# A change to a kernel

A Trainium2 kernel in raw Bass. Each change is traced through the code before it is run; then its result is given, and at the end why.

## The inputs

From the reference program:

~~~python
kernel_name = 'mk_early_fusion_d4_tok_img256_r4_1fc1f6'
~~~

The reference program's inputs, by name, type and shape:

~~~text
x: float32 [8, 3, 96, 96]
txt: float32 [8, 128, 64]
L0_tok_W: float32 [64, 768]
L0_tok_b: float32 [64]
L0_attn_in_proj_w: float32 [256, 64]
L0_attn_in_proj_b: float32 [256]
L0_attn_conv_w: float32 [128, 4]
L0_attn_conv_b: float32 [128]
L0_attn_x_proj_w: float32 [48, 128]
L0_attn_dt_proj_w: float32 [128, 16]
L0_attn_dt_proj_b: float32 [128]
L0_attn_A_log: float32 [128, 16]
L0_attn_D_ssm: float32 [128]
L0_attn_out_proj_w: float32 [64, 128]
L0_attn_out_proj_b: float32 [64]
L0_attn_ln1_g: float32 [64]
L0_attn_ln1_b: float32 [64]
L0_attn_fc1_w: float32 [256, 64]
L0_attn_fc1_b: float32 [256]
L0_attn_fc2_w: float32 [64, 256]
L0_attn_fc2_b: float32 [64]
L0_attn_ln2_g: float32 [64]
L0_attn_ln2_b: float32 [64]
L0_ffn_W1: float32 [64, 256]
L0_ffn_b1: float32 [256]
L0_ffn_Wg: float32 [256, 8]
L0_ffn_bg: float32 [8]
L0_ffn_Wd: float32 [8, 256, 64]
L0_ffn_bd: float32 [8, 64]
L1_attn_Wks: float32 [8, 64, 32]
L1_attn_Wqs: float32 [8, 64, 32]
L1_attn_Wvs: float32 [8, 64, 64]
L1_attn_Wo: float32 [8, 64, 64]
L1_ffn_hl_w: float32 [4, 16, 64]
L1_ffn_hl_b: float32 [4, 16]
L1_ffn_wq: float32 [4, 4, 16, 16]
L1_ffn_wk: float32 [4, 16, 16]
L1_ffn_wv: float32 [4, 16, 16]
L1_ffn_gate_w: float32 [4, 4, 64]
L1_ffn_gate_b: float32 [4, 4]
L1_ffn_ln_g: float32 [16]
L1_ffn_ln_b: float32 [16]
L1_ffn_fc1_w: float32 [16, 16]
L1_ffn_fc1_b: float32 [16]
L1_ffn_fc2_w: float32 [16, 16]
L1_ffn_fc2_b: float32 [16]
L1_ffn_fnorm_g: float32 [16]
L1_ffn_fnorm_b: float32 [16]
L1_ffn_fgate_w: float32 [4, 64]
L2_attn_w_qkv: float32 [1536, 64]
L2_attn_w_out: float32 [64, 512]
L2_attn_b_out: float32 [64]
L2_ffn_ln1_w: float32 [64]
L2_ffn_ln2_w: float32 [64]
L2_ffn_wq: float32 [64, 64]
L2_ffn_wk: float32 [32, 64]
L2_ffn_wv: float32 [32, 64]
L2_ffn_wo: float32 [64, 64]
L2_ffn_router_w: float32 [8, 64]
L2_ffn_w1: float32 [8, 170, 64]
L2_ffn_w2: float32 [8, 64, 170]
L2_ffn_w3: float32 [8, 170, 64]
L3_attn_Wq: float32 [64, 512]
L3_attn_bq: float32 [512]
L3_attn_Wk: float32 [64, 512]
L3_attn_bk: float32 [512]
L3_attn_Wv: float32 [64, 512]
L3_attn_bv: float32 [512]
L3_attn_Wo: float32 [512, 64]
L3_attn_bo: float32 [64]
L3_ffn_gamma: float32 [64]
L3_ffn_beta: float32 [64]
L3_ffn_Wr: float32 [64, 8]
L3_ffn_br: float32 [8]
L3_ffn_W1: float32 [8, 64, 128]
L3_ffn_b1: float32 [8, 128]
L3_ffn_W2: float32 [8, 128, 64]
L3_ffn_b2: float32 [8, 64]
~~~

## The kernel

This version passes the check below. Parts that the changes do not touch are left out, as marked.

~~~python
import math
from contextlib import ExitStack
import numpy as np
import concourse.bass as bass
from concourse import mybir
F32 = mybir.dt.float32
BF16 = mybir.dt.bfloat16
I32 = mybir.dt.int32
U32 = mybir.dt.uint32
ALU = mybir.AluOpType
ACT = mybir.ActivationFunctionType
X = mybir.AxisListType.X
# ... lines 13 to 17 left out
SEQ = N_IMG + N_TXT
TP = SEQ // 2
D = 64
G = 2
U = 2 * G
COLS = G * SEQ
GROUPS = 2
# ... lines 25 to 30 left out
BANK = 512
# ... lines 32 to 45 left out
def allocate(nc, ctx, w):
    def sb(name, shape, dt=F32):
        return ctx.enter_context(nc.sbuf_tensor(name, shape, dt))
    w.banks = ctx.enter_context(nc.psum_tensor("banks", [128, 8, BANK], F32))
    w.psum = [w.banks[:, i, :] for i in range(8)]
    NT = GROUPS * U
# ... lines 52 to 133 left out
def load_weights(nc, d, w, loaded_p):
    with ExitStack() as ctx:
        def sb(name, shape, dt=F32):
            return ctx.enter_context(nc.sbuf_tensor(name, shape, dt))
# ... lines 138 to 290 left out
        for n in range(4):
            at = slice(16 * n, 16 * n + 16)
# ... lines 293 to 336 left out
        def _(pe):
# ... lines 338 to 355 left out
            for c in range(GRID // 2):
                rows = slice(32 * c, 32 * c + 32)
# ... lines 358 to 369 left out
            for i, (vT, wo) in enumerate(((a1_WvT, a1_Wo), (a3_WvT, a3_Wo))):
                rows = vT.shape[2]
                for hd in range(8):
                    at = slice(64 * (hd % 2), 64 * (hd % 2) + 64)
# ... lines 374 to 430 left out
        def _(act):
# ... lines 432 to 434 left out
            act.activation(a_pos[:, :], w.A[:, :], ACT.Exp).then_inc(decay_exp, 1)
# ... lines 436 to 482 left out
        last = pe.transpose(w.psum[bank][0:f, u * TP:(u + 1) * TP], src[:, u, :], w.ident[0:TP, 0:TP])
    return last
def tok(nc, d, w, p):
    NB = G * GROUPS
# ... lines 487 to 502 left out
def mamba(nc, d, w):
    Q = NST * GROUPS
    with ExitStack() as ctx:
        def sb(name, shape, dt=F32):
            return ctx.enter_context(nc.sbuf_tensor(name, shape, dt))
# ... lines 508 to 511 left out
        NT = GROUPS * U
# ... lines 513 to 539 left out
        b_ps, c_ps, decay_ready, drive_ready, scanned, prod_ready, y_sum = map(
            sem, ("b_ps", "c_ps", "decay_ready", "drive_ready", "scanned", "prod_ready", "y_sum"))
# ... lines 542 to 545 left out
        ps = w.psum
# ... lines 547 to 554 left out
        def _(pe):
# ... lines 556 to 573 left out
            def spread(q):
                n, g = q // GROUPS, q % GROUPS
                if q >= 3:
                    pe.wait_ge(drive_ready, q - 2)
                    pe.wait_ge(prod_ready, q - 2)
# ... lines 579 to 587 left out
            for q in range(Q):
                n, g = q // GROUPS, q % GROUPS
                pe.wait_ge(prod_ready, q + 1)
# ... lines 591 to 618 left out
        def _(act):
            act.preload_act_table(ACT.Tanh)
            for g in range(GROUPS):
                act.wait_ge(turned, g + 1)
                act.activation(w.xT[0:D, g, :], ps[g][0:D, 0:COLS], ACT.Copy).then_inc(xT_ready, 1)
            for g in range(GROUPS):
                act.wait_ge(xz_ps, 2 * g + 1)
                act.activation(xi_pad[:, g, :, DCONV - 1:], ps[2 + 2 * g][:, 0:COLS].rearrange("p (b t) -> p b t", b=G),
                               ACT.Copy).then_inc(pad_ready, 1)
# ... lines 628 to 633 left out
            for g in range(GROUPS):
                act.wait_ge(bcd_ps, g + 1)
                act.activation(dt_low[:, g, :], ps[6 + g][0:DTR, 0:COLS], ACT.Copy).then_inc(low_ready, 1)
            act.preload_act_table_set("natural_log_exp_and_others")
            for g in range(GROUPS):
                act.wait_ge(dt_ps, g + 1)
                a_step.did(act.activation(expo[:, g, :], ps[2 + g][:, 0:COLS], ACT.Abs, bias=w.dt_b[:, 0:1]))
                act.activation(rest[:, g, :], ps[2 + g][:, 0:COLS], ACT.Relu, bias=w.dt_b[:, 0:1]).then_inc(soft_ready, 1)
# ... lines 642 to 644 left out
            for g in range(GROUPS):
                wait_back(a_step, act, GROUPS - 1 - g)
                act.activation(expo[:, g, :], expo[:, g, :], ACT.Ln, bias=1.0).then_inc(soft_ready, 1)
            act.wait_ge(zero_ready, 2)
            for q in range(Q):
# ... lines 650 to 654 left out
                act.activation(decay[:, q % 4, :, 1:], dt[:, g, :].rearrange("p (b t) -> p b t", b=G)[:, :, 1:],
                               ACT.Exp, scale=w.A[:, n:n + 1]).then_inc(decay_ready, 1)
            for g in range(GROUPS):
                act.wait_ge(y_turned, g + 1)
                act.activation(w.xT[0:D, g, :], ps[4 + g][0:D, 0:COLS], ACT.Copy).then_inc(yT_ready, 1)
# ... lines 660 to 669 left out
        def _(dve):
# ... lines 671 to 729 left out
            for q in range(Q + 2):
# ... lines 731 to 737 left out
                if 1 <= q <= Q:
# ... lines 739 to 741 left out
                    if s >= 3:
                        dve.wait_ge(prod_ready, s - 2)
# ... lines 744 to 746 left out
                if q >= 2:
# ... lines 748 to 752 left out
                    dve.tensor_tensor(prod[:, s % 3, :], ps[5 + s % 3][:, 0:COLS],
                                      state[:, s % 3, :, :].rearrange("p b t -> p (b t)"), ALU.mult
                                      ).then_inc(prod_ready, 1)
# ... lines 756 to 783 left out
def layer_memory(nc, ctx, layer):
    sems = []
    def sb(name, shape, dt=F32):
        return ctx.enter_context(nc.sbuf_tensor(f"{layer}_{name}", shape, dt))
# ... lines 788 to 805 left out
def combine(dve, w, steps, gates, prod, y_ps, y_read, summed, banks):
    NT = GROUPS * U
# ... lines 808 to 822 left out
def ffn0(nc, d, w):
    NT = GROUPS * U
    with ExitStack() as ctx:
# ... lines 826 to 828 left out
        best, code_max, total = sb("best", [TP, NT]), sb("code_max", [TP, NT]), sb("total", [TP, NT])
# ... lines 830 to 833 left out
        h_ps, hid_ready, logit_ps, z_ready, ex_ready, y_ps, y_read, summed = sem(
            "h_ps", "hid_ready", "logit_ps", "z_ready", "ex_ready", "y_ps", "y_read", "summed")
        block = ctx.enter_context(nc.Block())
        ps = w.psum
# ... lines 838 to 870 left out
        def _(act):
            act.preload_act_table(ACT.Gelu)
            for g in range(GROUPS):
                act.wait_ge(turned, g + 1)
                act.activation(w.xT[0:D, g, :], ps[g][0:D, 0:COLS], ACT.Copy).then_inc(xT_ready, 1)
# ... lines 876 to 879 left out
            for g in range(GROUPS):
                act.wait_ge(z_ready, g + 1)
                act.activation(tiles(ex, g), tiles(z, g), ACT.Exp).then_inc(ex_ready, 1)
        @block.vector
        def _(dve):
# ... lines 885 to 889 left out
            for g in range(GROUPS):
                wait_back(v_step, dve, GROUPS - 1 - g)
                logits = ps[g][0:TP, 0:U * 8].rearrange("p (u e) -> p u e", u=U)
                dve.tensor_tensor(tiles(z, g), logits, wide(best[:, g * U:(g + 1) * U], 8), ALU.subtract
                                  ).then_inc(z_ready, 1)
            dve.wait_ge(z_ready, GROUPS)
# ... lines 896 to 914 left out
def ffn3(nc, d, w):
    NT = GROUPS * U
    with ExitStack() as ctx:
# ... lines 918 to 920 left out
        best, code_max, total = sb("best", [TP, NT]), sb("code_max", [TP, NT]), sb("total", [TP, NT])
# ... lines 922 to 925 left out
        h_ps, hid_ready, logit_ps, z_ready, ex_ready, y_ps, y_read, summed = sem(
            "h_ps", "hid_ready", "logit_ps", "z_ready", "ex_ready", "y_ps", "y_read", "summed")
        block = ctx.enter_context(nc.Block())
        ps = w.psum
# ... lines 930 to 964 left out
        def _(act):
            act.preload_act_table(ACT.Gelu)
            for g in range(GROUPS):
                act.wait_ge(turned, g + 1)
                act.activation(w.xT[0:D, g, :], ps[g][0:D, 0:COLS], ACT.Identity, bias=w.f3_b[:, 0:1],
                               scale=w.f3_g[:, 0:1]).then_inc(xT_ready, 1)
# ... lines 971 to 974 left out
            for g in range(GROUPS):
                act.wait_ge(z_ready, g + 1)
                act.activation(tiles(ex, g), tiles(z, g), ACT.Exp).then_inc(ex_ready, 1)
        @block.vector
        def _(dve):
# ... lines 980 to 987 left out
            for g in range(GROUPS):
                wait_back(v_step, dve, GROUPS - 1 - g)
                logits = ps[g][0:TP, 0:U * 8].rearrange("p (u e) -> p u e", u=U)
                dve.tensor_tensor(tiles(z, g), logits, wide(best[:, g * U:(g + 1) * U], 8), ALU.subtract
                                  ).then_inc(z_ready, 1)
            dve.wait_ge(z_ready, GROUPS)
# ... lines 994 to 1033 left out
def attn1(nc, d, w):
    NT, NB = GROUPS * U, G * GROUPS
    W3 = 3 * TP
    with ExitStack() as ctx:
# ... lines 1038 to 1049 left out
        s_ps, probs_ready, o_ps, den_ready, o_read, summed = sem(
            "s_ps", "probs_ready", "o_ps", "den_ready", "o_read", "summed")
        block = ctx.enter_context(nc.Block())
        ps = w.psum
# ... lines 1054 to 1059 left out
        def _(pe):
# ... lines 1061 to 1077 left out
            def scores(b):
                g, at = b // G, (b % G) * SEQ
                if b:
                    pe.wait_ge(probs_ready, 4 * b)
                for c in range(2):
                    for r in range(4):
                        rows = slice(32 * r, 32 * r + 32)
                        k, q = feat[rows, g, c, at:at + SEQ], feat[rows, g, 2 + c, at:at + SEQ]
                        o = ps[r][0:TP, c * W3:(c + 1) * W3]
                        pe.matmul(o[:, 0:SEQ], k[:, 0:TP], q, start=True, stop=True)
                        last = pe.matmul(o[:, SEQ:W3], k[:, TP:SEQ], q[:, TP:SEQ], start=True, stop=True)
                        if c:
                            last.then_inc(s_ps, 1)
# ... lines 1091 to 1093 left out
            scores(0)
            for b in range(NB):
                if b + 1 < NB:
                    scores(b + 1)
# ... lines 1098 to 1109 left out
        def _(act):
            act.preload_act_table(ACT.Exp)
            for g in range(GROUPS):
                act.wait_ge(turned, g + 1)
                act.activation(w.xT[0:D, g, :], ps[g][0:D, 0:COLS], ACT.Copy).then_inc(xT_ready, 1)
            for g in range(GROUPS):
                for c in range(4):
# ... lines 1117 to 1119 left out
                    act.activation(below[:, c, :], ps[2 + c][:, 0:COLS], ACT.Relu, scale=-1.0).then_inc(below_ready, 1)
                for c in range(4):
                    act.wait_ge(below_ready, 4 * g + c + 1)
                    act.activation(below[:, c, :], below[:, c, :], ACT.Exp, scale=-1.0).then_inc(below_exp, 1)
                for u in range(U):
                    i = g * U + u
                    act.wait_ge(v_ps, i + 1)
                    act.activation(vals[:, i, :, 0:D], ps[6 + i % 2][0:TP, :].rearrange("p (h n) -> p h n", h=8),
                                   ACT.Copy).then_inc(v_ready, 1)
        @block.vector
        def _(dve):
# ... lines 1131 to 1136 left out
            def mask(b):
                for r in range(4):
                    dve.wait_ge(s_ps, 4 * b + r + 1)
# ... lines 1140 to 1143 left out
            def finish(b):
                for t in range(2):
                    dve.wait_ge(o_ps, 2 * b + t + 1)
                    both = w.banks[0:TP, 4 + 2 * t:6 + 2 * t, 0:4 * (D + 1)].rearrange("p c (h n) -> p c h n", h=4)
# ... lines 1148 to 1152 left out
                for t in range(2):
# ... lines 1154 to 1156 left out
                    both = w.banks[0:TP, 4 + 2 * t:6 + 2 * t, 0:4 * (D + 1)].rearrange("p c (h n) -> p c h n", h=4)
                    scale = den[:, t, :].rearrange("p (c h) -> p c h", c=2).unsqueeze(3).broadcast_to([TP, 2, 4, D])
                    dve.tensor_tensor(prod[:, t, :, :].rearrange("p (c h) n -> p c h n", c=2), both[:, :, :, 0:D],
                                      scale, ALU.mult).then_inc(o_read, 1)
# ... lines 1161 to 1174 left out
def attn2(nc, d, w):
    NT, NB = GROUPS * U, G * GROUPS
    with ExitStack() as ctx:
# ... lines 1178 to 1181 left out
        scale = sb("scale", [TP, 3, 8])
        keys = sb("keys", [TP, NT, 512])
# ... lines 1184 to 1193 left out
        ps = w.psum
        @block.gpsimd
        def _(pool):
# ... lines 1197 to 1199 left out
            for i in range(NT):
                pool.wait_ge(kv_scaled, i + 1)
                pool.tensor_tensor(scale[:, i % 3, :], scale[:, i % 3, :], w.neg_half[0:TP, 0:8], ALU.pow
                                   ).then_inc(root_ready, 1)
        @block.tensor
        def _(pe):
# ... lines 1206 to 1217 left out
            for b in range(NB):
# ... lines 1219 to 1221 left out
                for c in range(4):
                    at = slice(128 * c, 128 * c + 128)
                    for t in range(2):
                        last = pe.matmul(ps[6][:, at], vals[:, 2 * b + t, at], keys[:, 2 * b + t, at],
# ... lines 1226 to 1240 left out
                for t in range(2):
                    at = (b % G) * SEQ + t * TP
                    last = pe.matmul(ps[7][0:TP, 320 + t * D:320 + (t + 1) * D], w.xT[:, b // G, at:at + TP],
# ... lines 1244 to 1246 left out
        def _(act):
            for g in range(GROUPS):
                act.wait_ge(turned, g + 1)
                act.activation(w.xT[0:D, g, :], ps[6 + g][0:D, 0:COLS], ACT.Copy).then_inc(xT_ready, 1)
            for i in range(NT):
# ... lines 1252 to 1254 left out
                both = w.banks[0:TP, 2 * (i % 3):2 * (i % 3) + 2, :]
                act.activation(kv_sq[:, i % 2, :, :].rearrange("p (c h) n -> p c (h n)", c=2), both, ACT.Square
                               ).then_inc(sq_ready, 1)
                act.activation(keys[:, i, :], ps[2 * (i % 3)][0:TP, :], ACT.Copy).then_inc(k_ready, 1)
            act.wait_ge(zeroed, 1)
            for b in range(NB):
                act.wait_ge(dots_ps, b + 1)
                for half in range(2):
                    at = slice(half * D, half * D + D)
                    last = act.activation(dots[at, b % 2, :, at], ps[6][at, :].rearrange("p (c n) -> p c n", c=4)[:, :, at],
                                          ACT.Copy)
                last.then_inc(dots_ready, 1)
                act.wait_ge(m_ps, b + 1)
                act.activation(w.a2_M[0:D, b, :], ps[7][0:D, 256:256 + D], ACT.Copy, scale=1.0 / SEQ
                               ).then_inc(m_ready, 1)
        @block.vector
        def _(dve):
            normalize(dve, v_step, per_group(w.h, w.xn, squares, sums), 1e-5, var_ready, rstd_ready, 0, ready=xn_ready)
            for i in range(NT + 1):
# ... lines 1274 to 1280 left out
                if i:
                    dve.wait_ge(root_ready, i)
                    dve.tensor_tensor(vals[:, i - 1, :].rearrange("p (h n) -> p h n", h=8),
                                      ps[2 * ((i - 1) % 3) + 1][0:TP, :].rearrange("p (h n) -> p h n", h=8),
                                      wide(scale[:, (i - 1) % 3, :], D), ALU.mult).then_inc(v_ready, 1)
                if i < NT:
                    dve.wait_ge(kv_var_ready, i + 1)
                    dve.tensor_tensor(scale[:, i % 3, :], kv_var[:, i % 3, 0:8], kv_var[:, i % 3, 8:16], ALU.mult
                                      ).then_inc(kv_scaled, 1)
            for b in range(NB):
# ... lines 1291 to 1294 left out
                at = slice(2 * b, 2 * b + 2)
                dve.tensor_tensor(w.h[:, at, :], w.h[:, at, :], ps[7][0:TP, 320:320 + 2 * D].rearrange(
# ... lines 1297 to 1299 left out
class Softmax:
    W3 = 3 * TP
    def __init__(self, w, steps_of, index, q_of, k_of, v_of, width, units, sems):
        self.w, self.steps_of, self.index = w, steps_of, index
        self.q_of, self.k_of, self.v_of, self.width, self.units = q_of, k_of, v_of, width, units
        (self.zeroed, self.max3_ready, self.max_ps, self.max_ready, self.maxT_ps, self.maxT_ready, self.s_ps, self.probs_ready, self.o_ps,
         self.o_read) = sems
    def banks(self, i):
        return 2 * (i % 3)
    def pe_scores(self, pe, i, b, rows, cols, transposed):
        w, W3 = self.w, self.W3
        for j, r in enumerate(rows):
            for k, c in enumerate(cols):
                o = w.psum[self.banks(i) + j][0:TP, k * W3:(k + 1) * W3]
# ... lines 1314 to 1318 left out
                else:
                    parts = ((o[:, 0:SEQ], key[:, 0:TP], q, w.maskT[:, :], slice(0, SEQ)),
                             (o[:, SEQ:W3], key[:, TP:SEQ], q[:, TP:SEQ], w.maskT[:, 0:TP], slice(TP, SEQ)))
# ... lines 1322 to 1327 left out
    def pe_all(self, pe):
        S, NB = self.steps_of, self.units
        for b in range(NB):
            for s, (rows, cols) in enumerate(S):
# ... lines 1332 to 1334 left out
                self.pe_scores(pe, i, b, rows, cols, False).then_inc(self.max_ps, 1)
# ... lines 1336 to 1343 left out
        total = NB * len(S)
        for i in range(total + 2):
            if i < total:
# ... lines 1347 to 1350 left out
                elif i == 0:
                    pe.wait_ge(self.max_ready, total)
                self.pe_scores(pe, i, b, *S[s], True).then_inc(self.s_ps, 1)
            if i >= 2:
                self.pe_values(pe, i - 2)
    def pe_values(self, pe, i):
        S, W3 = self.steps_of, self.W3
        b, s = i // len(S), i % len(S)
        rows, cols = S[s]
# ... lines 1360 to 1365 left out
        for j, r in enumerate(rows):
            for k, c in enumerate(cols):
# ... lines 1368 to 1370 left out
                at = slice(m * f, (m + 1) * f)
                pe.matmul(self.w.psum[6][0:TP, at], pr[:, 0:TP], v0, start=True, stop=True)
                pe.matmul(self.w.psum[7][0:TP, at], pr[:, TP:SEQ], v0, start=True, stop=False)
                last = pe.matmul(self.w.psum[7][0:TP, at], pr[:, SEQ:W3], v1, start=False, stop=True)
        if s == len(S) - 1:
            last.then_inc(self.o_ps, 1)
    def act_all(self, act):
        S, NB = self.steps_of, self.units
        for i in range(NB * len(S)):
            act.wait_ge(self.s_ps, i + 1)
            if i >= 3 * len(S):
                act.wait_ge(self.o_ps, (i - 3) // len(S))
            act.activation(self.probs[:, i % 3, :, :], self.w.banks[0:TP, self.banks(i):self.banks(i) + 2, 0:2 * self.W3],
                           ACT.Exp).then_inc(self.probs_ready, 1)
    def dve_maxima(self, dve, out_of):
        S, NB = self.steps_of, self.units
        for b in range(NB):
            for s, (rows, cols) in enumerate(S):
                i = b * len(S) + s
                dve.wait_ge(self.max_ps, i + 1)
                both = self.w.banks[0:TP, self.banks(i):self.banks(i) + 2, 0:2 * self.W3].rearrange(
# ... lines 1392 to 1394 left out
    def dve_shifts(self, dve, steps):
# ... lines 1396 to 1403 left out
        for g in range(self.units // 2):
# ... lines 1405 to 1410 left out
            steps.did(dve.tensor_tensor(rest, ps, high, ALU.subtract))
# ... lines 1412 to 1415 left out
            dve.tensor_tensor(high[64:96, :], rest[64:96, :], mid[64:96, :], ALU.subtract).then_inc(self.maxT_ready, 1)
            dve.wait_ge(self.maxT_ready, g + 1)
    def memory(self, sb):
        NB = self.units
# ... lines 1420 to 1425 left out
SM_SEMS = ("max3_zeroed", "max3_ready", "max_ps", "max_ready", "maxT_ps", "maxT_ready", "s_ps", "probs_ready", "o_ps", "o_read")
def ffn1(nc, d, w):
    NT, NB = GROUPS * U, G * GROUPS
    R = U * 4
    with ExitStack() as ctx:
# ... lines 1431 to 1434 left out
        qf, kf = sb("qf", [128, GROUPS, 4, COLS]), sb("kf", [128, GROUPS, 4, COLS])
# ... lines 1436 to 1456 left out
        sm = Softmax(w, steps_of, lambda e, n: 4 * n + e, of_feat(qf), of_feat(kf),
# ... lines 1458 to 1460 left out
        ps = w.psum
# ... lines 1462 to 1532 left out
        def _(act):
            act.preload_act_table(ACT.Exp)
            for g in range(GROUPS):
                act.wait_ge(turned, g + 1)
                act.activation(w.xT[0:D, g, :], ps[g][0:D, 0:COLS], ACT.Copy).then_inc(xT_ready, 1)
            for g in range(GROUPS):
                act.wait_ge(sx_ps, g + 1)
                act.activation(sxT[:, g, :], ps[2 + g][0:D, 0:COLS], ACT.Copy).then_inc(sxT_ready, 1)
            for g in range(GROUPS):
                act.wait_ge(v_ps, g + 1)
                act.activation(vals[:, g * U:(g + 1) * U, :, 0:16], ps[7][0:TP, 0:U * D].rearrange(
                    "p (u n k) -> p u n k", u=U, n=4), ACT.Copy).then_inc(v_ready, 1)
                for j in range(8):
                    i = 8 * g + j
                    act.wait_ge(qk_ps, i + 1)
                    act.activation((kf, qf)[j % 2][:, g, j // 2, :], ps[4 + i % 3][:, 0:COLS], ACT.Copy
                                   ).then_inc(qk_read, 1)
            sm.act_all(act)
            for g in range(GROUPS):
                for c in range(2):
                    act.wait_ge(ov_turned, 2 * g + c + 1)
                    act.activation(ovT[:, c, g, :], ps[2 * g + c][:, 0:COLS], ACT.Copy).then_inc(ovT_ready, 1)
            for g in range(GROUPS):
                act.wait_ge(gz_ready, g + 1)
                act.activation(tiles(gs, g), tiles(gs, g), ACT.Exp).then_inc(gex_ready, 1)
            for i in range(3):
                for g in range(GROUPS):
                    act.wait_ge(t_ps, i * GROUPS + g + 1)
                    act.activation(w.xT[0:D, g, :], ps[g][0:D, 0:COLS], ACT.Copy).then_inc(t_ready, 1)
            for g in range(GROUPS):
                act.wait_ge(fz_ready, g + 1)
                act.activation(tiles(fg, g), tiles(fg, g), ACT.Exp).then_inc(fex_ready, 1)
        @block.vector
        def _(dve):
# ... lines 1567 to 1574 left out
            def out_of(b, t, s):
                rows, cols = steps_of[s]
                return sm.maxima[:, b, t, :].rearrange("p (n e) -> p e n", e=4)[:, rows[0]:rows[0] + 2, cols[0]:cols[0] + 2]
# ... lines 1578 to 1601 left out
            for g in range(GROUPS):
                wait_back(v_step, dve, GROUPS - 1 - g)
                dve.tensor_tensor(tiles(gs, g).rearrange("p u (n e) -> p (u n) e", n=4),
                                  ps[4 + g][0:TP, 0:U * 16].rearrange("p (r e) -> p r e", e=4),
                                  wide(tiles(gstat, g).rearrange("p u n -> p (u n)"), 4), ALU.subtract
# ... lines 1607 to 1633 left out
            def heads_norm(src, dst, i, gain, bias):
                normalize(dve, v_step, [(rows4(src, g), rows4(dst, g), rows4(squares, g), sums4[:, g * R:(g + 1) * R])
                                        for g in range(GROUPS)], 1e-8, var_ready, rstd_ready, i * GROUPS)
                for vec, op in ((gain, ALU.mult), (bias, ALU.add)):
# ... lines 1638 to 1662 left out
            for g in range(GROUPS):
                wait_back(v_step, dve, GROUPS - 1 - g)
                dve.tensor_tensor(tiles(fg, g), tok_ps(2 + g, 4), wide(fstat[:, g * U:(g + 1) * U], 4), ALU.subtract
# ... lines 1666 to 1684 left out
def ffn2(nc, d, w):
    NT = GROUPS * U
    with ExitStack() as ctx:
# ... lines 1688 to 1691 left out
        qf, kf = sb("qf", [128, GROUPS, COLS]), sb("kf", [128, GROUPS, COLS])
# ... lines 1693 to 1696 left out
        best, code_max, total = sb("best", [TP, NT]), sb("code_max", [TP, NT]), sb("total", [TP, NT])
# ... lines 1698 to 1703 left out
        h_ps, silu_ready, hh_ready, logit_ps, z_ready, ex_ready, y_ps, y_read, summed = sem(
            "h_ps", "silu_ready", "hh_ready", "logit_ps", "z_ready", "ex_ready", "y_ps", "y_read", "summed")
# ... lines 1706 to 1708 left out
        sm = Softmax(w, steps_of, lambda hd, c: 4 * c + hd, of_feat(qf), of_feat(kf),
# ... lines 1710 to 1712 left out
        ps = w.psum
# ... lines 1714 to 1779 left out
        def _(act):
            def turn(i):
                for g in range(GROUPS):
                    act.wait_ge(turned, i * GROUPS + g + 1)
                    act.activation(w.xT[0:D, g, :], ps[6 + g][0:D, 0:COLS], ACT.Copy).then_inc(xT_ready, 1)
            act.preload_act_table(ACT.Exp)
            turn(0)
            for g in range(GROUPS):
                act.wait_ge(v_ps, g + 1)
                act.activation(vals[:, g * U:(g + 1) * U, :, 0:16], ps[4 + g][0:TP, 0:U * 32].rearrange(
                    "p (u n k) -> p u n k", u=U, n=2), ACT.Copy).then_inc(v_ready, 1)
            sm.act_all(act)
            turn(1)
            act.preload_act_table(ACT.Silu)
# ... lines 1794 to 1799 left out
            for g in range(GROUPS):
                act.wait_ge(z_ready, g + 1)
                act.activation(tiles(ex, g), tiles(z, g), ACT.Exp).then_inc(ex_ready, 1)
        @block.vector
        def _(dve):
# ... lines 1805 to 1810 left out
            for g in range(GROUPS):
# ... lines 1812 to 1819 left out
                for j in range(2):
                    dve.wait_ge(rope_read, 4 * g + 2 * j + 2)
                    dve.tensor_tensor((qf, kf)[j][:, g, :], by_cos[:, j, :], by_sin[:, j, :], ALU.add
                                      ).then_inc(qk_ready, 1)
            def out_of(g, t, s):
                rows, cols = steps_of[s]
                return sm.maxima[:, g, t, :].rearrange("p (c h) -> p h c", h=4)[:, rows[0]:rows[0] + 2, :]
            sm.dve_maxima(dve, out_of)
            sm.dve_shifts(dve, v_step)
            for g in range(GROUPS):
# ... lines 1830 to 1833 left out
                for t in range(2):
                    wait_back(v_step, dve, 1 - t)
                    out = ps[6 + t][0:TP, 0:8 * 17].rearrange("p (c h k) -> p c h k", c=2, h=4)
                    scale = den[:, t, :].rearrange("p (c h) -> p c h", c=2).unsqueeze(3).broadcast_to([TP, 2, 4, 16])
                    dve.tensor_tensor(rn[:, g * U + t:(g + 1) * U:2, :].rearrange("p c (h k) -> p c h k", h=4),
                                      out[:, :, :, 0:16], scale, ALU.mult).then_inc(sm.o_read, 1)
# ... lines 1840 to 1851 left out
            for g in range(GROUPS):
                wait_back(v_step, dve, GROUPS - 1 - g)
                dve.tensor_tensor(tiles(z, g), tok_ps(g, 8), wide(best[:, g * U:(g + 1) * U], 8), ALU.subtract
                                  ).then_inc(z_ready, 1)
            dve.wait_ge(z_ready, GROUPS)
# ... lines 1857 to 1862 left out
            def over_groups(f, back=GROUPS - 1):
                for g in range(GROUPS):
                    wait_back(v_step, dve, back)
                    v_step.did(f(g, total[:, g * U:(g + 1) * U]))
            dve.wait_ge(ex_ready, GROUPS)
            over_groups(lambda g, t: dve.tensor_reduce(t, tiles(ex, g), X, ALU.add))
            over_groups(lambda g, t: dve.reciprocal(t, t))
            over_groups(lambda g, t: dve.tensor_tensor(tiles(ex, g), tiles(ex, g), wide(t, 8), ALU.mult))
            over_groups(lambda g, t: dve.tensor_tensor(tiles(hot, g), tiles(hot, g), tiles(ex, g), ALU.mult))
            over_groups(lambda g, t: dve.tensor_reduce(t, tiles(hot, g), X, ALU.add))
            over_groups(lambda g, t: dve.tensor_scalar(t, t, 1e-9, None, ALU.add))
            over_groups(lambda g, t: dve.reciprocal(t, t))
            over_groups(lambda g, t: dve.tensor_tensor(tiles(hot, g), tiles(hot, g), wide(t, 8), ALU.mult))
            v_step.wait(dve)
            combine(dve, w, v_step, hot, prod, y_ps, y_read, summed, Y_BANKS)
        return sems
# ... lines 1879 to 1884 stand in the diff
    HALF_PI = math.pi / 2.0
    BELOW_2PI = 6.2831845
    with ExitStack() as ctx:
        sb, sem, sems = layer_memory(nc, ctx, "attn3")
        sums = sb("sums", [TP, NT])
        qf, kf = sb("qf", [128, GROUPS, 4, COLS]), sb("kf", [128, GROUPS, 4, COLS])
        vals = sb("vals", [TP, NT, 512])
        step = [2, 2, SEQ]
        mag, low = sb("mag", [TP, 2] + step), sb("low", [TP, 2] + step)
        squares = low[:, 0, :, :, :].rearrange("p a c n -> p (a c n)")[:, 0:NT * D].rearrange("p (i n) -> p i n", n=D)
        z, frac, damp = (sb(n, [TP, STEPS] + step) for n in ("z", "frac", "damp"))
        cosine = sb("cosine", [TP, 2] + step)
        peak, total = sb("peak", [TP, STEPS, 4]), sb("total", [TP, STEPS, 4])
        half_pi = sb("half_pi", [TP, 1])
        aT = sb("aT", [TP, 2, 2, 4 * TP])
# ... lines 1900 to 1903 left out
        s_ps, mag_ready, low_ready, frac_ready, three_ready, above_ready, held_ready, filtered, peak_ready, shift_ready = sem(
            "s_ps", "mag_ready", "low_ready", "frac_ready", "three_ready", "above_ready", "held_ready", "filtered", "peak_ready", "shift_ready")
        exp_ready, recip_ready, z_ready, turns_ready, rest_ready, square_ready, damp_ready = sem(
            "exp_ready", "recip_ready", "z_ready", "turns_ready", "rest_ready", "square_ready", "damp_ready")
        sin_ready, cos_ready, prod_ready, sum_ready, a_ready, aT_ps, aT_ready, used, o_read = sem(
            "sin_ready", "cos_ready", "prod_ready", "sum_ready", "a_ready", "aT_ps", "aT_ready", "used", "o_read")
        block = ctx.enter_context(nc.Block())
        ps = w.psum
        def scores_of(j):
            b = 2 * (j % 2)
            return w.banks[0:TP, b:b + 2, 0:2 * SEQ].rearrange("p a (c n) -> p a c n", c=2)
        def flat(t, j):
            return t[:, j, :, :, :].rearrange("p a c n -> p (a c n)")
        @block.gpsimd
        def _(pool):
# ... lines 1919 to 1945 stand in the diff
                pe.wait_ge(xn_ready, g + 1)
                turn_tokens(pe, w, g, tiles(w.xn, g)).then_inc(turned, 1)
            for g in range(GROUPS):
                pe.wait_ge(xT_ready, g + 1)
                for c in range(4):
                    i = 4 * g + c
                    if i >= 2:
                        pe.wait_ge(q_ready, i - 1)
                        pe.wait_ge(k_ready, i - 1)
                    for wt, bank, done in ((w.a3_Wq, 2, q_ps), (w.a3_Wk, 4, k_ps)):
                        pe.matmul(ps[bank + i % 2][:, 0:COLS], wt[:, 2 * c:2 * c + 2, :].rearrange("p h k -> p (h k)"),
# ... lines 1957 to 1966 left out
            def turn_weights(j):
                i = j % STEPS
                pe.wait_ge(a_ready, j + 1)
                if j:
                    pe.wait_ge(aT_ready, j)
                for par in range(2):
                    for c in range(2):
                        for t in range(2):
                            last = pe.transpose(ps[4 + par][0:TP, (2 * c + t) * TP:(2 * c + t + 1) * TP],
                                                frac[:, i, par, c, t * TP:(t + 1) * TP], w.ident[0:TP, 0:TP])
                last.then_inc(aT_ps, 1)
            def weigh(j):
                tile, pair = j // 2, j % 2
                o = ps[6 + tile % 2][0:TP, 0:D]
                if pair == 0:
                    if tile >= 2:
                        pe.wait_ge(o_read, tile - 1)
                    pe.matmul(o, w.ones_row[:, 0:TP], w.a3_bo[:, :], start=True, stop=False)
                pe.wait_ge(aT_ready, j + 1)
                for par in range(2):
                    for c in range(2):
                        hd = 2 * (2 * pair + c) + par
                        for t in range(2):
                            stop = pair == 1 and par == 1 and c == 1 and t == 1
# ... lines 1991 to 2015 stand in the diff
                act.wait_ge(turned, g + 1)
                act.activation(w.xT[0:D, g, :], ps[g][0:D, 0:COLS], ACT.Copy).then_inc(xT_ready, 1)
            for g in range(GROUPS):
                for c in range(4):
                    i = 4 * g + c
                    act.wait_ge(k_ps, i + 1)
                    act.activation(kf[:, g, c, :], ps[4 + i % 2][:, 0:COLS], ACT.Copy).then_inc(k_ready, 1)
                for u in range(U):
                    i = g * U + u
# ... lines 2025 to 2069 stand in the diff
            for i in range(4 * GROUPS):
                dve.wait_ge(q_ps, i + 1)
                dve.tensor_copy(qf[:, i // 4, i % 4, :], ps[2 + i % 2][:, 0:COLS]).then_inc(q_ready, 1)
            def add_out(tile):
# ... lines 2074 to 2081 stand in the diff
                if s == 0:
                    dve.wait_ge(mag_ready, j + 1)
                    dve.tensor_scalar(lo, y, 1.0 / 3.0, MAGIC, ALU.mult, ALU.add).then_inc(low_ready, 1)
                elif s == 1:
                    dve.wait_ge(low_ready, j + 1)
                    dve.tensor_scalar(lo, lo, -MAGIC, 3.0, ALU.add, ALU.mult).then_inc(three_ready, 1)
                elif s == 2:
                    dve.wait_ge(frac_ready, j + 1)
                    dve.scalar_tensor_tensor(out=lo4, in0=y4, scalar=0.0, in1=scores_of(j), op0=ALU.is_ge,
                                             op1=ALU.mult).then_inc(above_ready, 1)
                elif s == 9:
                    dve.wait_ge(above_ready, j + 1)
                    dve.scalar_tensor_tensor(out=lo, in0=y, scalar=1.0, in1=lo, op0=ALU.is_lt,
                                             op1=ALU.mult).then_inc(held_ready, 1)
                elif s == 3:
                    dve.wait_ge(held_ready, j + 1)
                    dve.scalar_tensor_tensor(out=f4, in0=lo4, scalar=1.0 / PHI - 1.0, in1=scores_of(j), op0=ALU.mult,
                                             op1=ALU.add).then_inc(filtered, 1)
                elif s == 4:
                    dve.wait_ge(filtered, j + 1)
                    dve.tensor_reduce(peak[:, i, :], heads, X, ALU.max).then_inc(peak_ready, 1)
                elif s == 5:
                    dve.wait_ge(peak_ready, j + 1)
                    dve.tensor_scalar(peak[:, i, :], peak[:, i, :], -0.125, None, ALU.mult).then_inc(shift_ready, 1)
                elif s == 6:
                    dve.wait_ge(exp_ready, j + 1)
                    dve.reciprocal(total[:, i, :], total[:, i, :]).then_inc(recip_ready, 1)
                elif s == 7:
# ... lines 2110 to 2137 stand in the diff
    w = Core()
    with ExitStack() as ctx:
        allocate(nc, ctx, w)
        loaded_p = ctx.enter_context(nc.semaphore("loaded_p"))
        stored = ctx.enter_context(nc.semaphore("stored"))
        def clear(sems):
            for s in sems:
                nc.sync.sem_clear(s)
            nc.all_engine_barrier()
        clear(load_weights(nc, d, w, loaded_p))
        with nc.Fori(0, PASSES) as p:
# ... lines 2149 to 2153 left out
def store(nc, w, p, out, stored):
    NB = G * GROUPS
# ... lines 2156 to 2207 left out
~~~

## The check

Each version is built for the chip and then run in the instruction-level simulator with its race detector on. The run must end, and the outputs must be finite and agree with the reference within bounds. A version can fail by a data race, a semaphore race, a deadlock, NaN or inf, wrong values, a read of memory that it has not written, or a refusal by the build. The simulator fills memory that was never written with NaN and refuses most reads of bytes that still belong to an earlier tile.

## Change 1, to the kernel above

~~~diff
--- before.py
+++ after.py
@@ -1879,6 +1879,7 @@
 def attn3(nc, d, w):
     NT, NB = GROUPS * U, G * GROUPS
     STEPS = 2 * U
+    ALL = GROUPS * STEPS
     PHI = (1.0 + math.sqrt(5.0)) / 2.0
     C1, C2 = PHI * math.sqrt(2.0) * 51.85, math.pi / PHI
     TURN = C1 / (2.0 * math.pi)
@@ -1919,27 +1920,37 @@
             pool.memset(half_pi[:, :], HALF_PI).then_inc(const_ready, 1)
             pool.wait_ge(const_ready, 1)
             roots(pool, w, [s for s, in per_group(sums)], var_ready, rstd_ready, 0)
-            for g in range(GROUPS):
-                for t in range(STEPS + 3):
-                    i = t
-                    j = g * STEPS + i
-                    if i < STEPS:
-                        pool.wait_ge(three_ready, j + 1)
-                        pool.tensor_tensor(flat(mag, j % 2), flat(mag, j % 2), flat(low, j % 2), ALU.subtract
-                                           ).then_inc(frac_ready, 1)
-                    i -= 3
-                    j -= 3
-                    if i < 0:
-                        continue
-                    pool.wait_ge(z_ready, j + 1)
-                    pool.tensor_tensor(flat(damp, i), flat(z, i), flat(z, i), ALU.mult).then_inc(square_ready, 1)
-                    pool.wait_ge(turns_ready, j + 1)
-                    pool.tensor_tensor(flat(frac, i), flat(z, i), flat(frac, i), ALU.subtract).then_inc(rest_ready, 1)
+            def remainder(j):
+                pool.wait_ge(three_ready, j + 1)
+                pool.tensor_tensor(flat(mag, j % 2), flat(mag, j % 2), flat(low, j % 2), ALU.subtract
+                                   ).then_inc(frac_ready, 1)
+            def square(j):
+                i = j % STEPS
+                pool.wait_ge(z_ready, j + 1)
+                pool.tensor_tensor(flat(damp, i), flat(z, i), flat(z, i), ALU.mult).then_inc(square_ready, 1)
+            def product(j):
+                i = j % STEPS
+                pool.wait_ge(sin_ready, j + 1)
+                pool.wait_ge(damp_ready, j + 1)
+                pool.tensor_tensor(flat(damp, i), flat(frac, i), flat(damp, i), ALU.mult).then_inc(prod_ready, 1)
+            for t in range(STEPS + 3):
+                if t < STEPS:
+                    remainder(t)
+                if t >= 3:
+                    square(t - 3)
+                    pool.wait_ge(turns_ready, t - 2)
+                    pool.tensor_tensor(flat(frac, t - 3), flat(z, t - 3), flat(frac, t - 3), ALU.subtract
+                                       ).then_inc(rest_ready, 1)
+            for g in range(1, GROUPS):
+                for t in range(STEPS + 1):
+                    if t:
+                        remainder(g * STEPS + t - 1)
+                    if t < STEPS:
+                        product((g - 1) * STEPS + t)
                 for i in range(STEPS):
-                    j = g * STEPS + i
-                    pool.wait_ge(sin_ready, j + 1)
-                    pool.wait_ge(damp_ready, j + 1)
-                    pool.tensor_tensor(flat(damp, i), flat(frac, i), flat(damp, i), ALU.mult).then_inc(prod_ready, 1)
+                    square(g * STEPS + i)
+            for i in range(STEPS):
+                product((GROUPS - 1) * STEPS + i)
         @block.tensor
         def _(pe):
             for g in range(GROUPS):
@@ -1991,25 +2002,27 @@
                             last = pe.matmul(o, aT[:, j % 2, par, (2 * c + t) * TP:(2 * c + t + 1) * TP],
                                              vals[:, 2 * (tile // 2) + t, hd * D:(hd + 1) * D], start=False, stop=stop)
                 last.then_inc(used, 1)
-            for g in range(GROUPS):
-                for i in range(STEPS):
-                    j = g * STEPS + i
-                    tile, pair = j // 2, j % 2
-                    if j >= 2:
-                        pe.wait_ge(filtered, j - 1)
-                    at, keys = (tile % U) * TP, (tile % U) // 2 * SEQ
-                    for par in range(2):
-                        rows = slice(64 * par, 64 * par + 64)
-                        for c in range(2):
-                            last = pe.matmul(ps[2 * (j % 2) + par][0:TP, c * SEQ:(c + 1) * SEQ],
-                                             qf[rows, g, 2 * pair + c, at:at + TP],
-                                             kf[rows, g, 2 * pair + c, keys:keys + SEQ], start=True, stop=True)
-                    last.then_inc(s_ps, 1)
-                for i in range(STEPS + 1):
-                    if i < STEPS:
-                        turn_weights(g * STEPS + i)
-                    if i:
-                        weigh(g * STEPS + i - 1)
+            def scores(j):
+                g, tile, pair = j // STEPS, j // 2, j % 2
+                if j >= 2:
+                    pe.wait_ge(filtered, j - 1)
+                at, keys = (tile % U) * TP, (tile % U) // 2 * SEQ
+                for par in range(2):
+                    rows = slice(64 * par, 64 * par + 64)
+                    for c in range(2):
+                        last = pe.matmul(ps[2 * (j % 2) + par][0:TP, c * SEQ:(c + 1) * SEQ],
+                                         qf[rows, g, 2 * pair + c, at:at + TP],
+                                         kf[rows, g, 2 * pair + c, keys:keys + SEQ], start=True, stop=True)
+                last.then_inc(s_ps, 1)
+            for j in range(STEPS):
+                scores(j)
+            for j in range(ALL + 1):
+                if j + STEPS < ALL:
+                    scores(j + STEPS)
+                if j < ALL:
+                    turn_weights(j)
+                if j:
+                    weigh(j - 1)
         @block.scalar
         def _(act):
             for g in range(GROUPS):
@@ -2025,45 +2038,61 @@
                     act.wait_ge(v_ps, i + 1)
                     act.activation(vals[:, i, :], ps[6 + i % 2][0:TP, :], ACT.Copy, scale=1.0 / TURN).then_inc(v_ready, 1)
             act.wait_ge(const_ready, 1)
-            for g in range(GROUPS):
-                act.preload_act_table(ACT.Exp)
-                for t in range(STEPS + 4):
-                    i = t
-                    if i < STEPS:
-                        j = g * STEPS + i
-                        act.wait_ge(s_ps, j + 1)
-                        if j >= 2:
-                            act.wait_ge(held_ready, j - 1)
-                        act.activation(mag[:, j % 2, :, :, :], scores_of(j), ACT.Abs, scale=1618.0 / 8.0
-                                       ).then_inc(mag_ready, 1)
-                    i = t - 1
-                    if 0 <= i < STEPS:
-                        act.wait_ge(shift_ready, g * STEPS + i + 1)
-                        for m in range(4):
-                            last = act.activation(z[:, i, m // 2, m % 2, :], z[:, i, m // 2, m % 2, :], ACT.Exp,
-                                                  scale=0.125, bias=peak[:, i, m:m + 1], accum_out=total[:, i, m:m + 1])
-                        last.then_inc(exp_ready, 1)
-                    i = t - 4
-                    if 0 <= i < STEPS:
-                        act.wait_ge(square_ready, g * STEPS + i + 1)
-                        act.activation(flat(damp, i), flat(damp, i), ACT.Exp, scale=-1.0 / (TURN * TURN * PHI)
-                                       ).then_inc(damp_ready, 1)
+            def size(j):
+                act.wait_ge(s_ps, j + 1)
+                if j >= 2:
+                    act.wait_ge(held_ready, j - 1)
+                act.activation(mag[:, j % 2, :, :, :], scores_of(j), ACT.Abs, scale=1618.0 / 8.0).then_inc(mag_ready, 1)
+            def exponentials(j):
+                i = j % STEPS
+                act.wait_ge(shift_ready, j + 1)
+                for m in range(4):
+                    head = z[:, i, m // 2, m % 2, :]
+                    last = act.activation(head, head, ACT.Exp, scale=0.125, bias=peak[:, i, m:m + 1],
+                                          accum_out=total[:, i, m:m + 1])
+                last.then_inc(exp_ready, 1)
+            def damping(j):
+                i = j % STEPS
+                act.wait_ge(square_ready, j + 1)
+                act.activation(flat(damp, i), flat(damp, i), ACT.Exp, scale=-1.0 / (TURN * TURN * PHI)
+                               ).then_inc(damp_ready, 1)
+            def waves(j):
+                i = j % STEPS
+                act.wait_ge(rest_ready, j + 1)
+                act.activation(flat(frac, i), flat(frac, i), ACT.Sin, scale=BELOW_2PI).then_inc(sin_ready, 1)
+                if j >= 2:
+                    act.wait_ge(sum_ready, j - 1)
+                act.activation(flat(cosine, j % 2), flat(z, i), ACT.Sin, scale=-C2 / TURN, bias=half_pi[:, 0:1]
+                               ).then_inc(cos_ready, 1)
+            def copy_turned(j):
+                act.wait_ge(aT_ps, j + 1)
+                if j >= 2:
+                    act.wait_ge(used, j - 1)
+                act.activation(aT[:, j % 2, :, :], w.banks[0:TP, 4:6, 0:4 * TP], ACT.Copy).then_inc(aT_ready, 1)
+            act.preload_act_table(ACT.Exp)
+            for t in range(STEPS + 4):
+                if t < STEPS:
+                    size(t)
+                if 1 <= t <= STEPS:
+                    exponentials(t - 1)
+                if t >= 4:
+                    damping(t - 4)
+            for g in range(1, GROUPS + 1):
                 act.preload_act_table(ACT.Sin)
-                for i in range(STEPS + 1):
-                    j = g * STEPS + i
-                    if i < STEPS:
-                        act.wait_ge(rest_ready, j + 1)
-                        act.activation(flat(frac, i), flat(frac, i), ACT.Sin, scale=BELOW_2PI).then_inc(sin_ready, 1)
-                        if j >= 2:
-                            act.wait_ge(sum_ready, j - 1)
-                        act.activation(flat(cosine, j % 2), flat(z, i), ACT.Sin, scale=-C2 / TURN, bias=half_pi[:, 0:1]
-                                       ).then_inc(cos_ready, 1)
-                    if i:
-                        j -= 1
-                        act.wait_ge(aT_ps, j + 1)
-                        if j >= 2:
-                            act.wait_ge(used, j - 1)
-                        act.activation(aT[:, j % 2, :, :], w.banks[0:TP, 4:6, 0:4 * TP], ACT.Copy).then_inc(aT_ready, 1)
+                for t in range(STEPS + 2):
+                    if g < GROUPS and 1 <= t <= STEPS:
+                        size(g * STEPS + t - 1)
+                    if t < STEPS:
+                        waves((g - 1) * STEPS + t)
+                    if t >= 2:
+                        copy_turned((g - 1) * STEPS + t - 2)
+                if g < GROUPS:
+                    act.preload_act_table(ACT.Exp)
+                    for t in range(STEPS + 2):
+                        if t < STEPS:
+                            exponentials(g * STEPS + t)
+                        if t >= 2:
+                            damping(g * STEPS + t - 2)
         @block.vector
         def _(dve):
             normalize(dve, v_step, per_group(w.h, w.xn, squares, sums), 1e-5, var_ready, rstd_ready, 0, ready=xn_ready)
@@ -2074,8 +2103,8 @@
                 dve.wait_ge(used, 2 * tile + 2)
                 dve.tensor_tensor(w.h[:, tile, :], w.h[:, tile, :], ps[6 + tile % 2][0:TP, 0:D], ALU.add
                                   ).then_inc(o_read, 1)
-            def stage(g, i, s):
-                j = g * STEPS + i
+            def stage(j, s):
+                g, i = j // STEPS, j % STEPS
                 y, lo, f = flat(mag, j % 2), flat(low, j % 2), flat(z, i)
                 y4, lo4, f4 = mag[:, j % 2, :, :, :], low[:, j % 2, :, :, :], z[:, i, :, :, :]
                 heads = f4.rearrange("p a c n -> p (a c) n")
@@ -2110,28 +2139,57 @@
                     dve.wait_ge(recip_ready, j + 1)
                     dve.scalar_tensor_tensor(out=heads, in0=heads, scalar=TURN, in1=wide(total[:, i, :], SEQ),
                                              op0=ALU.mult, op1=ALU.mult).then_inc(z_ready, 1)
+                elif s == 10:
+                    dve.wait_ge(turns_ready, j + 1)
+                    dve.tensor_tensor(flat(frac, i), f, flat(frac, i), ALU.subtract).then_inc(rest_ready, 1)
                 else:
                     dve.wait_ge(z_ready, j + 1)
                     if g:
                         dve.wait_ge(aT_ps, j - STEPS + 1)
                     dve.tensor_scalar(flat(frac, i), f, MAGIC, -MAGIC, ALU.add, ALU.add).then_inc(turns_ready, 1)
-            for g in range(GROUPS):
+            def sum_up(j):
+                i = j % STEPS
+                dve.wait_ge(prod_ready, j + 1)
+                dve.wait_ge(cos_ready, j + 1)
+                dve.tensor_tensor(flat(damp, i), flat(damp, i), flat(cosine, j % 2), ALU.add).then_inc(sum_ready, 1)
+            def times_weight(j):
+                i = j % STEPS
+                dve.wait_ge(sum_ready, j + 1)
+                dve.tensor_tensor(flat(frac, i), flat(damp, i), flat(z, i), ALU.mult).then_inc(a_ready, 1)
+            for t in range(STEPS + 3):
+                for s, behind in ((8, 3), (0, 0), (4, 1), (1, 0), (5, 1), (6, 2), (2, 0), (7, 2), (9, 0), (3, 0)):
+                    if 0 <= t - behind < STEPS:
+                        stage(t - behind, s)
+            for g in range(1, GROUPS + 1):
                 for t in range(STEPS + 3):
-                    for s, behind in ((8, 3), (0, 0), (4, 1), (1, 0), (5, 1), (6, 2), (2, 0), (7, 2), (9, 0), (3, 0)):
-                        if 0 <= t - behind < STEPS:
-                            stage(g, t - behind, s)
-                for i in range(STEPS + 2):
-                    j = g * STEPS + i
-                    if i < STEPS:
-                        dve.wait_ge(prod_ready, j + 1)
-                        dve.wait_ge(cos_ready, j + 1)
-                        dve.tensor_tensor(flat(damp, i), flat(damp, i), flat(cosine, j % 2), ALU.add).then_inc(sum_ready, 1)
-                    if 1 <= i <= STEPS:
-                        dve.wait_ge(sum_ready, j)
-                        dve.tensor_tensor(flat(frac, i - 1), flat(damp, i - 1), flat(z, i - 1), ALU.mult
-                                          ).then_inc(a_ready, 1)
-                    if i >= 3 and i % 2 == 1:
-                        add_out((j - 3) // 2)
+                    now, before = g * STEPS + t - 1, (g - 1) * STEPS + t
+                    filtering, peaks, weighing = g < GROUPS and 1 <= t <= STEPS, g < GROUPS and 2 <= t < STEPS + 2, t < STEPS
+                    if filtering:
+                        stage(now, 0)
+                    if peaks:
+                        stage(now - 1, 4)
+                    if filtering:
+                        stage(now, 1)
+                    if peaks:
+                        stage(now - 1, 5)
+                    if weighing:
+                        sum_up(before)
+                    if filtering:
+                        stage(now, 2)
+                    if weighing:
+                        times_weight(before)
+                    if filtering:
+                        stage(now, 9)
+                    if t % 2 == 0 and before >= 4 and 2 <= t <= STEPS:
+                        add_out((before - 4) // 2)
+                    if filtering:
+                        stage(now, 3)
+                if g < GROUPS:
+                    for t in range(STEPS + 2):
+                        for s, behind in ((8, 1), (6, 0), (10, 2), (7, 0)):
+                            if 0 <= t - behind < STEPS:
+                                stage(g * STEPS + t - behind, s)
+            add_out(NT - 1)
             dve.wait_ge(o_read, NT)
         return sems
 def early_fusion(nc, d, out):
~~~

### Trace

1. Hunks in order. (a) `ALL = GROUPS * STEPS`: with GROUPS=2, U=4, STEPS=8, ALL=16, NT=8. (b) Pool: group 0 keeps remainder, square and rest. In a middle phase it interleaves `remainder(8..15)` with `product(0..7)`, then runs `square(8..15)` and `product(8..15)`; Pool drops rest for group 1. Touches mag, low, z, damp, frac. (c) PE: `scores(j+8)` moves ahead of `turn_weights(j)` and `weigh(j-1)`. Touches banks 0-3 beside 4-7. (d) Act: `size(8..15)` moves into the Sin phase of group 0. (e) DVE: `stage` takes `j`, gains s==10 (rest for group 1), and filtering of group 1 is interleaved with `sum_up`, `times_weight` and `add_out`. No allocation changes.

2. Names and indices. `stage` computes `g, i = j // STEPS, j % STEPS`, so `if g:` in the last branch still means group 1. `scores` derives g as j//8, and tile%4 from j//2, the same values as before. Every slot index uses j%8 or j%2, which stays in range. Operands of s==10 are two fp32 SBUF tensors of the same start partition on the Vector engine, which is legal.

3. Who increments rest_ready? Pool gives 1..8, then DVE's `stage(8,10)` gives 9. Could DVE's increment meet Act's `act.wait_ge(rest_ready, j + 1)` for j<=7? `stage(8,10)` comes after `stage(8,6)`, which waits `exp_ready, 9`. That increment comes from `exponentials(8)`, which Act issues after `waves(7)` has waited for rest_ready 8. So all eight Pool increments precede the ninth, and the two sources cannot mix.

4. Interleaved phase, first trips (g=1).
DVE t=0: `sum_up(0)`, `times_weight(0)`. Act t=0: `waves(0)`. Pool t=0: `product(0)`, needing sin 1 and damp 1. PE j=0: `scores(8)` waits filtered 7, met in phase 0, then `turn_weights(0)` waits a_ready 1.
DVE t=1: `stage(8,0)` waits mag_ready 9; Act t=1 does `size(8)` first, needing s_ps 9 and held_ready 7. Then `stage(8,1)` raises three_ready to 9, Pool runs `remainder(8)` then `product(1)`, and DVE `sum_up(1)` needs prod_ready 2. `three_ready` is raised before that wait, so it is met. `stage(8,2)` needs frac_ready 9, already issued ahead of product(1). No cycle here.

5. Middle trip, t=4. DVE `add_out(0)` waits used 2, placed before `stage(11,3)`. `weigh(1)` is at PE j=2, after `scores(10)` (filtered 9, from `stage(8,3)` at t=1) and `turn_weights(2)` (a_ready 3, t=2). It needs aT_ready 2: `copy_turned(1)` at Act t=3, behind `size(10)` (s_ps 11) and `waves(3)` (sum_ready 2). Nothing there needs DVE past t=3.
General form: Act `size(7+t)` needs `scores(7+t)` at PE j=t-1, behind `turn_weights(t-2)` and `weigh(t-3)`, both fed by `copy_turned(t-3)` at Act t-1, and needs filtered 6+t, from DVE trip t-2. All are earlier trips.

6. Output accumulators: does weigh stall against o_read? `weigh(4)` at j=5 needs o_read 1, from t=4. `weigh(6)` at j=7 needs o_read 2, from `add_out(1)` at t=6, whose used 4 is `weigh(3)` at j=4. At t=8, `add_out(2)` needs used 6, `weigh(5)` at j=6; `scores(15)` comes at j=7 after it. In phase g=2, before = 8+t: t=2,4,6,8 give tiles 3,4,5,6, and `add_out(NT - 1)` gives 7. All eight tiles appear once, in order.

7. Phase boundary. PE j=8 issues `turn_weights(8)`, waiting a_ready 9, before `weigh(7)`. Does anyone need weigh(7) before `times_weight(8)`? `add_out(3)` is at g=2 t=2, after it; `copy_turned(9)` waits used 8 at Act t=3. Act's g=1 tail, `copy_turned(7)`, needs only aT_ps 8, from `turn_weights(7)` at j=7. `stage(15,8)` waits aT_ps 8 likewise. DVE g=1 t=9 finishes `stage(15,4)` and `(15,5)`, so `exponentials(15)` has shift_ready 16.
Final loops: Act t=2 `damping(8)` needs square_ready 9, Pool `square(8)` needs z_ready 9, from DVE t=0. Fine. The last trip ends with `weigh(15)` at j=16, fed by `copy_turned(15)` at Act g=2 t=9, then `add_out(7)` on used 16.

8. z is reused early now. `stage(8+i,3)` overwrites z[i] at DVE t=i+1. Old readers of the finished z[i]: `waves(i)` on Act, covered by `sum_up(i)`'s `dve.wait_ge(cos_ready, j + 1)`; Pool's rest, which precedes that wave through rest_ready; DVE's `stage(i,8)`, which precedes Pool's rest through turns_ready; Pool's square, through square_ready, damp_ready, prod_ready; and `times_weight(i)`, earlier on DVE. For the last, `stage(8+i,9)` follows it in the queue and `stage(8+i,3)` waits on held_ready from that instruction; the Trainium skill's PSUM page calls the Vector queue strict FIFO. Every reader is done.

9. frac and damp. `stage(8+i,8)` writes frac[i] after `dve.wait_ge(aT_ps, j - STEPS + 1)`, so the transpose has read it; product(i) read it before prod_ready i+1. `square(8+i)` writes damp[i] after z_ready 9+i, which DVE raises after `times_weight(i)` read damp. s==10 waits turns_ready j+1, which follows z_ready j+1, so both its inputs have landed. cosine[j%2] is rewritten after sum_ready j-1. peak[i] and total[i] were last read before z_ready of group 0.

10. mag, low and PSUM banks. `size(8)` writes mag[0] after held_ready 7, when job 6 is past its last mag read. low[j%2] is rewritten by `stage(j,0)`, two jobs after stage 3; Pool's reading of job j-2 ended before frac_ready j-1, which stage 2 awaited. `scores(j)` reuses its bank pair after `filtered` j-1. Within a job, Act and DVE share a score bank only in order, through mag_ready. Banks 4-5 are held by `aT_ready` before the next transpose, and 6-7 by `o_read`. The PSUM page warns that a first matmul clears a whole bank × quadrant; scores and transposes do not touch banks 6-7, so the open weigh sums survive.

11. Tables. `size` now runs Abs while the Sin set is loaded. The ScalarE page states that abs and copy appear in every set as filler, so the result stays right. Exp for group 1 waits for `act.preload_act_table(ACT.Exp)`.

12. Left-out lines: the waits of PE between lines 1957 and 1966 guard the first scores; the change leaves them in place before `scores(0)`.

13. Weighing. No cycle, unguarded reuse or mixed increment was found. The riskiest new access is the write of z[i] by `stage(8+i,3)` during group 0's weighing, closed by `dve.wait_ge(cos_ready, j + 1)` and `dve.wait_ge(prod_ready, j + 1)` in `sum_up`. The second risk, rest_ready's two producers, is closed by the exp_ready chain. The forecast is a pass.

Verdict before the run: it passes the check (chance of passing: 90 in 100).

### Result

The version passed the check.

## Why change 1 passed

A near version failed with a data race:

~~~text
RaceCondition: Single-core race (core 0)
WRITE(attn3_z) without proper synchronization with prior op READ(attn3_z) which is Activation instruction #383, but this WRITE is only synchronized with Activation instructions through #381.
Prior Instruction I-6420 : ACT Activation out=[dt.float32@attn3_cosine_set:[[1312, 82], [1, 656]]] in=[dt.float32@attn3_z_set:[[5248, 82], [1, 656]], dt.float32@attn3_half_pi_set:[[1, 82], [1, 1]], -0.10282310207877414, 0] func=ActivationFunctionType.Sin  update:S[attn3_cos_ready]++1
[cut]
~~~

From that version to this one (the hunks that bear on the fault; 3 others are left out):

~~~diff
--- before.py
+++ after.py
@@ -2079,7 +2081,7 @@
                 act.preload_act_table(ACT.Sin)
                 for t in range(STEPS + 2):
+                    if g < GROUPS and 1 <= t <= STEPS:
+                        size(g * STEPS + t - 1)
                     if t < STEPS:
-                        if g < GROUPS:
-                            size(g * STEPS + t)
                         waves((g - 1) * STEPS + t)
                     if t >= 2:
@@ -2161,13 +2163,13 @@
             for g in range(1, GROUPS + 1):
                 for t in range(STEPS + 3):
-                    now, before = g * STEPS + t, (g - 1) * STEPS + t - 1
-                    filtering, weighing = g < GROUPS and t < STEPS, 1 <= t <= STEPS
+                    now, before = g * STEPS + t - 1, (g - 1) * STEPS + t
+                    filtering, peaks, weighing = g < GROUPS and 1 <= t <= STEPS, g < GROUPS and 2 <= t < STEPS + 2, t < STEPS
                     if filtering:
                         stage(now, 0)
-                    if g < GROUPS and weighing:
+                    if peaks:
                         stage(now - 1, 4)
                     if filtering:
                         stage(now, 1)
-                    if g < GROUPS and weighing:
+                    if peaks:
                         stage(now - 1, 5)
                     if weighing:
~~~

The likeliest place to break is the early reuse of `z`. While group 0 is still being weighed, `stage(j, 3)` writes the filtered scores of a group 1 job into the slot `z[:, i, ...]` of the group 0 job eight earlier, and the cosine of `waves` reads that slot.

In this version `now` is `g * STEPS + t - 1` and `before` is `(g - 1) * STEPS + t`. The slot written in trip t therefore belongs to job t-1. Its `sum_up` ran a trip earlier and held DVE at `dve.wait_ge(cos_ready, j + 1)`.

In the near version the offsets stood the other way round: `now` was `g * STEPS + t` and `before` was one behind. At t=0, `stage(8, 3)` wrote slot 0, while `sum_up(0)` came only at t=1.

The message fits. It names a write of `attn3_z` against a Sin that reads `attn3_z` and increments `attn3_cos_ready`, instruction #383, with the write ordered only through #381. The near Act order was `size(8)` and then the two Sins of `waves(0)`, so #381 is likely `size(8)`, known to DVE through `mag_ready`. The writing instruction is not named; it is likely `stage(8, 3)`.

The rule comes from the message: a write must be ordered after the earlier read.

The trace in hindsight. The forecast was right. Step 8 decided it: `stage(8+i,3)` writes `z[i]` at t=i+1, and `sum_up(i)` at t=i has already waited for `cos_ready` i+1. The near version's message concerns exactly that reader.

One detail of step 7 is false: `copy_turned(7)` does not need only aT_ps 8, since it also waits for `used` 6. That comes from `weigh(5)` at PE j=6, ahead of `turn_weights(7)` in the same queue, so the verdict does not change. Recounted values that hold: filtered 7 for `scores(8)`, used 2 for `add_out(0)` at t=4, tiles 3 to 6 in the last phase and 7 after it, and aT_ps 8 for `stage(15,8)`.

Step 12 rests on left-out lines. The pass settles, for the simulator, the doubts about cycles, the two producers of `rest_ready` and buffer reuse; none was shown on a chip.

To carry over. When two job groups are interleaved over shared slots, compare by hand, for one trip, the slot that the new group writes with the job whose last-reader semaphore the writing engine has already waited for, including readers on other engines.
